# A change to a kernel

A Trainium2 kernel in raw Bass. Each change is traced through the code before it is run; then its result is given, and at the end why.

## The inputs

The reference program's inputs, by name, type and shape:

~~~text
x: float32 [6250, 256]
src: int32 [200000]
dst: int32 [200000]
L0_gnn_W: float32 [256, 256]
L0_gnn_a_l: float32 [1, 4, 64]
L0_gnn_a_r: float32 [1, 4, 64]
L0_mix_Wqkv: float32 [1536, 256]
L0_mix_Wout: float32 [256, 512]
L0_mix_bout: float32 [256]
L0_ffn_gate_w: float32 [256, 8]
L0_ffn_gate_b: float32 [8]
L0_ffn_w1: float32 [8, 256, 1024]
L0_ffn_b1: float32 [8, 1024]
L0_ffn_w2: float32 [8, 1024, 256]
L0_ffn_b2: float32 [8, 256]
~~~

## The kernel

This version passes the check below. Parts that the changes do not touch are left out, as marked.

~~~python
from contextlib import ExitStack
import concourse.bass as bass
from concourse import mybir
F32 = mybir.dt.float32
I32 = mybir.dt.int32
BF16 = mybir.dt.bfloat16
ALU = mybir.AluOpType
ACT = mybir.ActivationFunctionType
AX = mybir.AxisListType.X
RMAX = bass.bass_isa.ReduceOp.max
ds = bass.ds
P = 128
NODES, D, EDGES = 6250, 256, 200000
HEADS, HD = 4, 64
MH, INNER = 8, 512
EXPERTS, FF = 8, 1024
CAP = -(-5 * NODES // (4 * EXPERTS))
ALPHA, EPS = 0.2, 1e-5
NT = -(-NODES // P)
CT = 7
CH = NT // CT
LAST = NODES - (NT - 1) * P
KC = D // P
ROW = D + HEADS
# ... lines 25 to 45 left out
PRIME = 16
def setup_consts(nc, m):
    ctx = ExitStack()
    with ctx:
# ... lines 50 to 52 left out
        def _(pool):
            nc.gpsimd.memset(m.ident[:, :], 0.0).then_inc(made, 1)
            nc.gpsimd.memset(m.ones[:, :], 1.0)
            nc.gpsimd.memset(m.tri[:, :], 1.0).then_inc(made, 1)
            nc.gpsimd.memset(m.zeros[:, :], 0.0)
            nc.gpsimd.iota(m.lane[:, :], [[0, 1]], base=0, channel_multiplier=1)
            nc.gpsimd.iota(m.iota[:, :], [[1, P]], base=0, channel_multiplier=0,
                           allow_small_or_imprecise_dtypes=True)
            nc.gpsimd.iota(m.iota_row[:, :], [[1, STEPS + HOTS]], base=0, channel_multiplier=0,
                           allow_small_or_imprecise_dtypes=True)
            pool.wait_ge(made, 2)
            nc.gpsimd.affine_select(out=m.ident[:, :], in_=m.ident[:, :], compare_op=ALU.not_equal, fill=1.0,
# ... lines 65 to 95 stand in the diff
        top = sb("n_top", [P, HEADS])
        psx, psh = m.ps[0:2], m.ps[2:4]
# ... lines 98 to 185 stand in the diff
            nc.vector.scalar_tensor_tensor(out=hl[:, :, 4:8], in0=hl[:, :, 4:8], scalar=ALPHA, in1=hl[:, :, 4:8],
                                           op0=ALU.mult, op1=ALU.max).then_inc(link_v, 1)
            dve.wait_ge(link_v, total + 2)
            parts = m.src_parts[:, :].rearrange("p (v s) -> p v s", s=PARTS)
            for s in range(PARTS):
                nc.vector.tensor_copy(parts[:, :, s], m.hlr[:, :]).then_inc(link_v, 1)
                dve.wait_ge(link_v, total + 3 + 2 * s)
                if s < PARTS - 1:
                    nc.vector.tensor_tensor(m.hlr[:, :], m.hlr[:, :], parts[:, :, s], ALU.subtract).then_inc(link_v, 1)
# ... lines 195 to 241 stand in the diff
    ctx = ExitStack()
    with ctx:
        sem = lambda n: ctx.enter_context(nc.semaphore(n))
        sb = lambda n, s, d=F32: ctx.enter_context(nc.sbuf_tensor(n, s, d))
        loaded, stage_done, turned = sem("s_load"), sem("s_stage"), sem("s_turn")
        keys = [sb("s_keys0", [P, COLS]), sb("s_keys1", [P, COLS])]
        src_sb, dst_sb = keys[1][:, :].bitcast(I32), sb("s_dst", [P, COLS], I32)
        bits = sb("s_bits", [P, 8], I32)
        sign = sb("s_sign", [P, 8])
        turn = sb("s_turns", [P, 8])
# ... lines 252 to 264 left out
        w_in, w_turned, w_copied, w_ready = sem("k_win"), sem("k_wturn"), sem("k_wcopy"), sem("k_wready")
# ... lines 266 to 268 left out
        xk_ok, kv_ok, v_read, k_read, scale_ok, ks_ok, dots_ok = (
            sem(f"k_{n}") for n in ("xk", "kv", "vread", "kread", "scale", "ks", "dots"))
# ... lines 271 to 275 left out
        var = [sb(f"k_var{q}", [P, 2 * MH]) for q in range(2)]
# ... lines 277 to 279 left out
        m_in, m_made, m_taken, cleared = sem("k_min"), sem("k_mmade"), sem("k_mtaken"), sem("k_clr")
        xs_ok, mixed, based = sem("k_xs"), sem("k_mixed"), sem("k_based")
# ... lines 282 to 290 left out
        def done_kv(n, per=1):
            return n * per + (PRIME + per)
# ... lines 293 to 297 left out
        def _(pool):
            pool.sem_inc(scale_ok, PRIME)
            pool.sem_inc(ks_ok, PRIME)
            nc.gpsimd.memset(ks[1][:, :], 0.0)
            nc.gpsimd.memset(v_sb[1][:, :], 0.0).then_inc(cleared, 1)
            nc.gpsimd.memset(power[:, :], -0.5).then_inc(scale_ok, 1)
            pool.wait_ge(scale_ok, PRIME + 1)
            with pool.Fori(0, KVT // 2) as g:
                for q in range(2):
# ... lines 307 to 309 left out
                    pool.sem_inc(m.held, 1)
                    link = n * 3 + (PRIME + 2)
                    nc.gpsimd.tensor_scalar(var[q][:, :], var[q][:, :], 1.0 / HD, EPS, ALU.mult,
                                            ALU.add).then_inc(scale_ok, 1)
                    pool.wait_ge(scale_ok, link)
                    nc.gpsimd.tensor_tensor(scale[:, :], var[q][:, :], power[:, :], ALU.pow).then_inc(scale_ok, 1)
                    pool.wait_ge(scale_ok, link + 1)
                    nc.gpsimd.tensor_tensor(scale[:, 0:MH], scale[:, 0:MH], scale[:, MH:2 * MH],
                                            ALU.mult).then_inc(scale_ok, 1)
                    pool.wait_ge(scale_ok, link + 2)
                    pool.wait_ge(dots_ok, done_kv(n - 2))
                    nc.gpsimd.tensor_tensor(heads(ks[q][:, :]), heads(k_sb[q][:, :]),
                                            scale[:, 0:MH].unsqueeze(2).to_broadcast([P, MH, HD]),
                                            ALU.mult).then_inc(ks_ok, 1)
            pool.wait_ge(k_read, done_kv(KVT - 1))
            nc.gpsimd.memset(dots_sb, 0.0).then_inc(cleared, 1)
# ... lines 326 to 328 left out
        def _(act):
            for s in (xk_ok, v_read, k_read):
                act.sem_inc(s, PRIME)
            for q in range(4):
                act.wait_ge(w_turned, q + 1)
                nc.scalar.activation(w_kv[:, :, 2 * q * P:2 * (q + 1) * P],
                                     m.ps[q][:, :].rearrange("p (k f) -> p k f", k=KC), ACT.Copy).then_inc(w_copied, 1)
            nc.scalar.activation(xk[0][:, :], m.xt_all[:, 0:D], ACT.Copy).then_inc(xk_ok, 1)
            with act.Fori(0, KVT // 2) as g:
                for q in range(2):
                    n = g * 2 + q
                    act.wait_ge(kv_ok, done_kv(n - 1, 2))
                    act.sem_inc(m.held, 1)
                    nc.scalar.activation(xk[1 - q][:, :], m.xt_all[:, ds((n + 1) * D, D)], ACT.Copy).then_inc(xk_ok, 1)
# ... lines 343 to 352 left out
            act.wait_ge(cleared, 2)
# ... lines 354 to 366 left out
            for s in (xs_ok, based):
                act.sem_inc(s, PRIME)
            nc.scalar.activation(xk[0][:, :], m.xt_all[:, 0:D], ACT.Copy).then_inc(xs_ok, 1)
            with act.Fori(0, KVT // 2) as g:
                for q in range(2):
                    n = g * 2 + q
                    act.wait_ge(mixed, done_kv(n - 1))
                    act.sem_inc(m.held, 1)
                    nc.scalar.activation(xk[1 - q][:, :], m.xt_all[:, ds((n + 1) * D, D)], ACT.Copy).then_inc(xs_ok, 1)
                    act.wait_ge(mixed, done_kv(n))
                    act.sem_inc(m.held, 1)
                    nc.scalar.activation(m.xt_all[:, ds(n * D, D)], m.ps[4 + q][:, 0:D], ACT.Copy).then_inc(based, 1)
        @block.sync
        def _(sp):
            sp.dma_start(w_nat[:, :, :], Wqkv[INNER:3 * INNER, :].rearrange("(j p) c -> p j c", p=P)).then_inc(w_in, 16)
# ... lines 382 to 391 left out
        def _(dve):
            done = [0]
            cur = [0]
            def then(ins):
                ins.then_inc(stage_done, 1)
                done[0] += 1
                dve.wait_ge(stage_done, done[0])
# ... lines 399 to 422 left out
            nc.vector.tensor_reduce(w_mean[:, :], wv, AX, ALU.add).then_inc(w_ready, 1)
            dve.wait_ge(w_ready, 1)
            nc.vector.tensor_scalar(w_mean[:, :], w_mean[:, :], 1.0 / HD, None, ALU.mult).then_inc(w_ready, 1)
# ... lines 426 to 500 left out
            dve.wait_ge(stage_done, done[0])
# ... lines 502 to 512 left out
        def _(pe):
            pe.sem_inc(kv_ok, PRIME)
            pe.sem_inc(dots_ok, PRIME - 1)
            pe.wait_ge(w_in, 16)
# ... lines 517 to 524 left out
            def dots(n, q):
                pe.wait_ge(ks_ok, done_kv(n))
                for j in range(INNER // P):
                    ins = nc.tensor.matmul(ps_dots[:, j * P:(j + 1) * P], v_sb[q][:, j * P:(j + 1) * P],
                                           ks[q][:, j * P:(j + 1) * P], start=False, stop=False)
                ins.then_inc(dots_ok, 1)
            def project(n, q, bank, column, read, last_use):
                pe.wait_ge(xk_ok, done_kv(n))
                pe.wait_ge(read, done_kv(last_use))
                for k in range(KC):
                    ins = nc.tensor.matmul(bank[:, :], xk[q][:, k * P:(k + 1) * P], w_kv[:, k, column:column + INNER],
                                           start=k == 0, stop=k == KC - 1)
                ins.then_inc(kv_ok, 1)
# ... lines 538 to 566 left out
            def mix(first, until):
                with pe.Fori(first, until) as g:
                    for q in range(2):
                        n = g * 2 + q
                        pe.wait_ge(xs_ok, done_kv(n))
# ... lines 572 to 578 left out
            pe.sem_inc(mixed, PRIME)
            pe.wait_ge(cleared, 1)
# ... lines 581 to 607 left out
def attention_steps(nc, m):
    ctx = ExitStack()
    with ctx:
        sem = lambda n: ctx.enter_context(nc.semaphore(n))
        sb = lambda n, s, d=F32: ctx.enter_context(nc.sbuf_tensor(n, s, d))
        tile_base = sb("e_base", [P, NT + 1])
        index_ok = sem("e_index")
        landed = [sem(f"e_land{r}") for r in range(RING)]
        arrived = sem("e_arrived")
        rows = sb("e_rows", [P, RING * GT * ROW])
        index = [sb(f"e_index{r}", [P, GT], I32) for r in range(RING)]
        rel_ok, hot_ok, turned_ok, back_ok, src_ok = (sem(f"e_{n}") for n in ("rel", "hot", "turned", "back", "src"))
        link_s, raw_ok, exp_ok, msg_ok, summed, taken = (sem(f"e_{n}") for n in
# ... lines 621 to 630 left out
        def done(n, per=1):
            return n * per + (PRIME + per)
        @block.sync
        def _(sp):
            with sp.Fori(0, GROUPS // RING) as n:
                for s in range(RING):
                    sp.wait_ge(landed[s], (n + 1) * (16 * GT))
                    sp.sem_inc(arrived, 1)
            sp.sem_inc(arrived, AHEAD)
        @block.gpsimd
        def _(pool):
            with pool.Fori(0, GROUPS // RING) as n:
                for s in range(RING):
                    need = pool.value_load(m.needed[0:1, ds(n * RING + s, 1)], min_val=0, max_val=STEPS)
                    pool.wait_ge(msg_ok, need * 2 + PRIME)
                    nc.gpsimd.tensor_copy(index[s][:, :],
                                          m.dst_of[:, ds((n * RING + s) * GT, GT)]).then_inc(index_ok, 1)
                    pool.wait_ge(index_ok, n * RING + (s + 1))
                    pool.sem_inc(m.held, 1)
# ... lines 650 to 656 left out
        def _(dve):
            for s in (rel_ok, hot_ok, link_s, raw_ok, msg_ok, taken):
                dve.sem_inc(s, PRIME)
            nc.vector.tensor_scalar(tile_base[:, :], m.iota[:, 0:NT + 1], float(P), None, ALU.mult).then_inc(rel_ok, 1)
# ... lines 661 to 664 left out
            def one_hot(n, b, i, buf):
                dve.wait_ge(hot_ok, done(n - 1))
                nc.vector.tensor_scalar(rel[:, :], m.src_of[:, ds(i * GT, GT)], tile_base[:, ds(b, 1)], None,
                                        ALU.subtract).then_inc(rel_ok, 1)
                dve.wait_ge(rel_ok, done(n) + 1)
                dve.wait_ge(summed, done(n - HOTS))
# ... lines 671 to 674 left out
            def logits(n, part):
                dve.wait_ge(src_ok, done(n))
                dve.wait_ge(exp_ok, done(n - 1))
                nc.vector.tensor_reduce(vals[:, :, :], by_value, AX, ALU.add).then_inc(link_s, 1)
                dve.wait_ge(link_s, n * 3 + (PRIME + 1))
                nc.vector.tensor_tensor(raw[:, :, :], part[:, :, D:ROW], vals[:, :, 0:HEADS], ALU.add).then_inc(link_s, 1)
                dve.wait_ge(link_s, n * 3 + (PRIME + 2))
                nc.vector.scalar_tensor_tensor(out=raw[:, :, :], in0=raw[:, :, :], scalar=ALPHA, in1=raw[:, :, :],
                                               op0=ALU.mult, op1=ALU.max).then_inc(link_s, 1)
# ... lines 684 to 690 left out
            def messages(n, part, buf):
                dve.wait_ge(exp_ok, done(n))
                for h in range(2):
                    t = slice(h * HT, (h + 1) * HT)
                    nc.vector.tensor_tensor(msg[:, buf, t, 0:D].rearrange("p t (h d) -> p t h d", h=HEADS),
                                            part[:, t, 0:D].rearrange("p t (h d) -> p t h d", h=HEADS),
                                            msg[:, buf, t, D:ROW].unsqueeze(3).to_broadcast([P, HT, HEADS, HD]),
                                            ALU.mult).then_inc(msg_ok, 1)
            def take(n, b, buf):
                dve.wait_ge(summed, done(n))
                dve.wait_ge(taken, done(n - 1))
                nc.vector.tensor_tensor(m.acc[:, ds(b * ROW, ROW)], m.acc[:, ds(b * ROW, ROW)], ps_out[buf][:, 0:ROW],
                                        ALU.add).then_inc(taken, 1)
# ... lines 704 to 725 left out
        def _(act):
            for s in (back_ok, exp_ok):
                act.sem_inc(s, PRIME)
            def back(n):
                act.wait_ge(src_ok, done(n - 1))
                for h in range(2):
                    act.wait_ge(turned_ok, n * 2 + (PRIME + h + 1))
                    nc.scalar.activation(hot_tr[:, h * HT * P:(h + 1) * HT * P], ps_hot[h][:, :],
                                         ACT.Copy).then_inc(back_ok, 1)
            def exponentials(n, buf):
                act.wait_ge(raw_ok, done(n))
                act.wait_ge(summed, done(n - 2))
                nc.scalar.activation(msg[:, buf, :, D:ROW], raw[:, :, :], ACT.Exp).then_inc(exp_ok, 1)
# ... lines 739 to 747 left out
        def _(pe):
            for s in (turned_ok, src_ok, summed):
                pe.sem_inc(s, PRIME - 1 if s is summed else PRIME)
# ... lines 751 to 754 left out
            def turn(n, buf):
                pe.wait_ge(hot_ok, done(n))
                pe.wait_ge(back_ok, done(n - 1, 2))
                for h in range(2):
                    for t in range(HT):
                        at = (h * HT + t) * P
                        ins = nc.tensor.transpose(ps_hot[h][:, t * P:(t + 1) * P], hot[:, buf, at:at + P],
                                                  m.ident[:, :])
                    ins.then_inc(turned_ok, 1)
            def look_up(n, b):
                pe.wait_ge(back_ok, done(n, 2))
                pe.wait_ge(raw_ok, done(n - 1))
                w = 2 * HEADS * PARTS
                for t in range(GT):
                    ins = nc.tensor.matmul(ps_src[:, t * w:(t + 1) * w], hot_tr[:, t * P:(t + 1) * P],
                                           m.src_parts[:, ds(b * w, w)], start=True, stop=True)
                ins.then_inc(src_ok, 1)
            def sums(n, hot_buf, buf):
                pe.wait_ge(taken, done(n - 2))
                for h in range(2):
                    pe.wait_ge(msg_ok, n * 2 + (PRIME + h + 1))
                    for t in range(h * HT, (h + 1) * HT):
                        ins = nc.tensor.matmul(ps_out[buf][:, 0:ROW], hot[:, hot_buf, t * P:(t + 1) * P],
                                               msg[:, buf, t, :], start=t == 0, stop=t == GT - 1)
                ins.then_inc(summed, 1)
# ... lines 780 to 782 left out
            with pe.Fori(0, STEPS // PASS) as g:
# ... lines 784 to 788 left out
def sum_and_route(nc, m, gate_w, gate_b, w1, w2, slots):
    ctx = ExitStack()
    with ctx:
        sem = lambda n: ctx.enter_context(nc.semaphore(n))
        sb = lambda n, s, d=F32: ctx.enter_context(nc.sbuf_tensor(n, s, d))
        w_in, early = sem("m_win"), sem("m_early")
        g_w = sb("m_gw", [P, KC, EXPERTS])
        g_row = sb("m_grow", [1, EXPERTS])
        sum_ok, var_ok, std_ok, xn_ok = (sem(f"m_{n}") for n in ("sum", "var", "std", "xn"))
        den = sb("m_den", [P, CT, HEADS])
        stats = sb("m_stats", [P, CT, 6])
        mv = sb("m_mv", [P, CT, 2])
        var, std, rstd = (sb(f"m_{n}sb", [P, CT]) for n in ("var", "std", "rstd"))
        xn = [sb(f"m_xn{q}", [P, CT, D]) for q in range(2)]
        xt_ok, xts_ok, lg_ok = sem("m_xt"), sem("m_xts"), sem("m_lg")
        xts = sb("m_xtsb", [P, CT, D])
        pick_ok, exp_ok, count_ok, place_ok = (sem(f"m_{n}") for n in ("pick", "exp", "count", "place"))
        wide_of = lambda n: sb(n, [P, CT, EXPERTS])
        high, pick, wide, excess, counted = (wide_of(f"m_{n}") for n in ("high", "picksb", "wide", "excess", "counted"))
        peak, first, prob, pos, kept, base, seat = (sb(f"m_{n}", [P, CT]) for n in
                                                    ("peak", "first", "prob", "pos", "kept", "base", "seat"))
        order = sb("m_order", [P, EXPERTS])
        real = sb("m_real", [P, 1])
        carry = sb("m_carry", [P, EXPERTS])
        tot = sb("m_tot", [P, EXPERTS])
        idx = [sb(f"m_idx{q}", [P, CT], I32) for q in range(2)]
        sent, gone = [sem(f"m_sent{q}") for q in range(2)], sem("m_gone")
        lg = [m.ps[4 + q][:, 0:CT * EXPERTS].rearrange("p (t e) -> p t e", e=EXPERTS) for q in range(2)]
        SUMS, PICKS, PLACES = 6, 6, 10
        upto, whole = (m.ps[6 + i][:, 0:CT * EXPERTS].rearrange("p (t e) -> p t e", e=EXPERTS) for i in range(2))
# ... lines 819 to 829 stand in the diff
            sp.dma_start(g_row[:, :], gate_b.rearrange("(a n) -> a n", a=1)).then_inc(w_in, 16)
            for q in range(2):
                load_expert(sp, m, w1, w2, q, q, early)
            sp.sem_inc(gone, PRIME)
            with sp.Fori(0, CH // 2) as pair:
                for q in range(2):
                    sp.wait_ge(sent[q], (pair + 1) * (16 * CT))
                    sp.sem_inc(gone, 1)
            sp.wait_ge(early, 64)
        @block.tensor
        def _(pe):
# ... lines 841 to 847 stand in the diff
                        pe.wait_ge(xts_ok, g * CT + (PRIME + t - 1))
                        for k in range(KC):
                            last = nc.tensor.transpose(m.ps[2 + t % 2][:, k * P:(k + 1) * P],
                                                       xn[q][:, t, k * P:(k + 1) * P], m.ident[:, :])
                        last.then_inc(xt_ok, 1)
                    if t >= 1:
                        pe.wait_ge(xts_ok, g * CT + (PRIME + t))
                        for k in range(KC):
                            nc.tensor.matmul(lg[q][:, t - 1, :], xts[:, t - 1, k * P:(k + 1) * P], g_w[:, k, :],
                                             start=k == 0, stop=False)
                        last = nc.tensor.matmul(lg[q][:, t - 1, :], m.ones[0:1, :], g_row[0:1, :], start=False, stop=True)
                last.then_inc(lg_ok, 1)
                pe.wait_ge(pick_ok, done(g, PICKS))
                pe.wait_ge(place_ok, done(g - 1, PLACES))
                nc.tensor.matmul(upto[:, :, :], m.tri[:, :], pick[:, :, :], start=True, stop=False)
                for t in range(1, CT):
                    nc.tensor.matmul(upto[:, t:CT, :], m.ones[:, :], pick[:, 0:CT - t, :], start=False, stop=False)
                nc.tensor.matmul(upto[:, :, :], m.ident[:, :], carry[:, :].unsqueeze(1).to_broadcast([P, CT, EXPERTS]),
                                 start=False, stop=True)
                nc.tensor.matmul(whole[:, :, :], m.ones[:, :], pick[:, :, :], start=True, stop=True).then_inc(count_ok, 1)
            chunks(pe, chunk)
        @block.scalar
        def _(act):
            for s in (std_ok, xts_ok, exp_ok):
                act.sem_inc(s, PRIME)
# ... lines 873 to 879 stand in the diff
                    nc.scalar.activation(xts[:, t, :], m.ps[2 + t % 2][:, 0:D], ACT.Copy).then_inc(xts_ok, 1)
                if more:
                    deviations(g + 1)
                act.wait_ge(pick_ok, done(g, PICKS))
# ... lines 884 to 893 stand in the diff
                dve.sem_inc(s, PRIME)
            wide3 = lambda a: a[:, :].unsqueeze(2).to_broadcast([P, CT, EXPERTS])
            order3 = order[:, :].unsqueeze(1).to_broadcast([P, CT, EXPERTS])
            def stage(semaphore, g, per):
                count = [0]
                def then(ins):
                    ins.then_inc(semaphore, 1)
                    count[0] += 1
                    dve.wait_ge(semaphore, g * per + (PRIME + count[0]))
                return then
            def sums(g):
                then = stage(sum_ok, g, SUMS)
                acc = m.acc[:, ds(g * CT * ROW, CT * ROW)].rearrange("p (t c) -> p t c", c=ROW)
                then(nc.vector.tensor_scalar(den[:, :, :], acc[:, :, D:ROW], 1e-37, None, ALU.max))
                then(nc.vector.reciprocal(den[:, :, :], den[:, :, :]))
                then(nc.vector.tensor_tensor(acc[:, :, 0:D].rearrange("p t (h d) -> p t h d", h=HEADS),
                                             acc[:, :, 0:D].rearrange("p t (h d) -> p t h d", h=HEADS),
                                             den[:, :, :].unsqueeze(3).to_broadcast([P, CT, HEADS, HD]), ALU.mult))
                then(nc.vector.tensor_tensor(acc[:, :, 0:D], acc[:, :, 0:D],
                                             m.xt_all[:, ds(g * CT * D, CT * D)].rearrange("p (t c) -> p t c", c=D),
                                             ALU.add))
                dve.sem_inc(m.held, 1)
                for t in range(CT):
                    last = nc.vector.bn_stats(stats[:, t, :], m.acc[:, ds((g * CT + t) * ROW, D)])
                then(last)
                dve.sem_inc(m.held, 1)
                for t in range(CT):
                    last = nc.vector.bn_aggr(mv[:, t, :], stats[:, t, :])
                then(last)
                nc.vector.tensor_scalar(var[:, :], mv[:, :, 1], EPS, None, ALU.add).then_inc(var_ok, 1)
            def norm(g, q):
                dve.wait_ge(std_ok, done(g))
                nc.vector.reciprocal(rstd[:, :], std[:, :]).then_inc(xn_ok, 1)
                dve.wait_ge(xn_ok, g * (CT + 1) + (PRIME + 1))
                dve.wait_ge(gone, done(g - 2))
                for t in range(CT):
                    nc.vector.tensor_scalar(xn[q][:, t, :], m.acc[:, ds((g * CT + t) * ROW, D)], mv[:, t, 0:1],
                                            rstd[:, t:t + 1], ALU.subtract, ALU.mult).then_inc(xn_ok, 1)
            def picks(g, q, last=False):
                then = stage(pick_ok, g, PICKS)
                dve.wait_ge(lg_ok, done(g))
                then(nc.vector.tensor_reduce(peak[:, :], lg[q], AX, ALU.max))
                then(nc.vector.tensor_tensor(high[:, :, :], lg[q], wide3(peak), ALU.is_equal))
                then(nc.vector.tensor_tensor(high[:, :, :], high[:, :, :], order3, ALU.mult))
# ... lines 938 to 941 left out
                else:
                    nc.vector.tensor_tensor(pick[:, 0:CT - 1, :], order3[:, 0:CT - 1, :],
                                            wide3(first)[:, 0:CT - 1, :], ALU.is_equal)
                    then(nc.vector.scalar_tensor_tensor(
                        out=pick[:, CT - 1, :], in0=order[:, :], scalar=first[:, CT - 1:CT],
                        in1=real[:, 0:1].to_broadcast([P, EXPERTS]), op0=ALU.is_equal, op1=ALU.mult))
            def places(g, q, last=False):
                then = stage(place_ok, g, PLACES)
                at = ds(g * CT, CT)
                dve.wait_ge(exp_ok, done(g))
                then(nc.vector.tensor_reduce(prob[:, :], excess[:, :, :], AX, ALU.add))
                nc.vector.reciprocal(prob[:, :], prob[:, :])
                dve.wait_ge(count_ok, done(g))
                nc.vector.tensor_reduce(tot[:, :], whole.rearrange("p t e -> p e t"), AX, ALU.add)
                then(nc.vector.tensor_tensor(counted[:, :, :], upto, pick[:, :, :], ALU.mult))
                nc.vector.tensor_tensor(carry[:, :], carry[:, :], tot[:, :], ALU.add)
                then(nc.vector.tensor_reduce(pos[:, :], counted[:, :, :], AX, ALU.add))
                if not last:
                    then(nc.vector.tensor_scalar(kept[:, :], pos[:, :], float(CAP), None, ALU.is_le))
                else:
                    nc.vector.tensor_scalar(seat[:, :], pos[:, :], 1.0, None, ALU.is_ge)
                    then(nc.vector.tensor_scalar(kept[:, :], pos[:, :], float(CAP), None, ALU.is_le))
                    nc.vector.tensor_tensor(kept[:, :], kept[:, :], seat[:, :], ALU.mult).then_inc(sum_ok, 1)
                    dve.wait_ge(sum_ok, CH * SUMS + PRIME + 1)
                nc.vector.tensor_scalar(base[:, :], first[:, :], float(-CAP), float(CAP * EXPERTS - 1) + 1e6, ALU.mult,
                                        ALU.add)
                nc.vector.tensor_scalar(seat[:, :], pos[:, :], float(CAP), 1.0, ALU.min, ALU.max)
                then(nc.vector.tensor_tensor(m.weight[:, at], prob[:, :], kept[:, :], ALU.mult))
                then(nc.vector.scalar_tensor_tensor(out=base[:, :], in0=kept[:, :], scalar=-1e6, in1=base[:, :],
                                                    op0=ALU.mult, op1=ALU.add))
                then(nc.vector.tensor_tensor(idx[q][:, :], base[:, :], pos[:, :], ALU.add))
                then(nc.vector.scalar_tensor_tensor(out=seat[:, :], in0=first[:, :], scalar=float(-CAP), in1=seat[:, :],
                                                    op0=ALU.mult, op1=ALU.add))
                then(nc.vector.tensor_scalar(seat[:, :], seat[:, :], float(CAP * EXPERTS - 1), None, ALU.add))
                dve.sem_inc(m.held, 1)
                then(nc.vector.tensor_copy(m.from_slot[:, at], seat[:, :]))
            nc.vector.memset(carry[:, :], 0.0)
            nc.vector.tensor_scalar(order[:, :], m.iota[:, 0:EXPERTS], -1.0, float(EXPERTS), ALU.mult, ALU.add)
            nc.vector.tensor_scalar(real[:, :], m.lane[:, :], float(LAST), None, ALU.is_lt)
            sums(0)
            norm(0, 0)
            with dve.Fori(0, CH // 2) as pair:
                for q in range(2):
                    g = pair * 2 + q
                    sums(g + 1)
                    picks(g, q)
                    norm(g + 1, 1 - q)
                    places(g, q)
            picks(CH - 1, 0, last=True)
# ... lines 991 to 997 stand in the diff
                    nc.gpsimd.indirect_dma_start(
                        out=slots, out_offset=bass.IndirectOffsetOnAxis(ap=idx[q][:, t:t + 1], axis=0),
                        in_=xn[q][:, t, :], in_offset=None, bounds_check=EXPERTS * CAP - 1,
                        oob_is_err=False).then_inc(sent[q], 16)
            chunks(pool, chunk)
            for q in range(2):
                pool.wait_ge(sent[q], 16 * CT * ((CH + 1 - q) // 2))
def load_expert(sp, m, w1, w2, e, q, loaded):
    sp.dma_start(m.w1_sb[q][:, :, :], w1[ds(e, 1), :, :].rearrange("e (k p) f -> p (e k) f", p=P)).then_inc(loaded, 16)
    sp.dma_start(m.w2_sb[q][:, :, :], w2[ds(e, 1), :, :].rearrange("e (f p) d -> p (e f) d", p=P)).then_inc(loaded, 16)
def experts(nc, m, slots, w1, b1, w2, b2, results):
    ctx = ExitStack()
    with ctx:
        sem = lambda n: ctx.enter_context(nc.semaphore(n))
        sb = lambda n, s, d=F32: ctx.enter_context(nc.sbuf_tensor(n, s, d))
# ... lines 1013 to 1018 left out
        b_in, b_turned, b_ok = sem("f_bin"), sem("f_bturn"), sem("f_bok")
        loaded = [sem(f"f_load{q}") for q in range(2)]
        stored = [sem(f"f_store{q}") for q in range(2)]
        turned, turned_ok, mid, mid_ok, y_ok, y_out = (sem(f"f_{n}") for n in
# ... lines 1023 to 1034 left out
        def _(sp):
            def load_rows(e, q):
                sp.dma_start(rows[q][:, 0:FULL, :], slots[ds(e * CAP, FULL * P), :].rearrange(
                    "(j p) d -> p j d", p=P)).then_inc(loaded[q], 16)
                sp.dma_start(rows[q][0:TAIL, FULL, :], slots[ds(e * CAP + FULL * P, TAIL), :]).then_inc(loaded[q], 16)
            def store(e, q):
                sp.wait_ge(y_out, e * ST + (PRIME + ST))
                sp.dma_start(results[ds(e * CAP, FULL * P), :].rearrange("(j p) d -> p j d", p=P),
                             y_sb[q][:, 0:FULL, :]).then_inc(stored[q], 16)
                sp.dma_start(results[ds(e * CAP + FULL * P, TAIL), :],
                             y_sb[q][0:TAIL, FULL, :]).then_inc(stored[q], 16)
            for q in range(2):
                sp.sem_inc(stored[q], PRIME)
                sp.sem_inc(loaded[q], 32)
# ... lines 1049 to 1051 left out
            with sp.Fori(0, PAIRS - 1) as pair:
                for q in range(2):
                    e = pair * 2 + q
# ... lines 1055 to 1057 left out
                    store(e, q)
            for q in range(2):
                store(EXPERTS - 2 + q, q)
# ... lines 1061 to 1063 left out
        def _(pe):
            pe.sem_inc(y_ok, PRIME)
# ... lines 1066 to 1072 left out
            def expert(pair, q, turn_next):
# ... lines 1074 to 1083 left out
                if turn_next:
                    pe.wait_ge(loaded[1 - q], (pair + q) * 64 + 64)
# ... lines 1086 to 1109 left out
        def _(act):
            act.sem_inc(mid_ok, PRIME)
            act.wait_ge(b_turned, 1)
            nc.scalar.activation(b1_t[:, :], m.ps[2][:, 0:EXPERTS * FT], ACT.Copy).then_inc(b_ok, 1)
            act.wait_ge(b_ok, 1)
            with act.Fori(0, EXPERTS) as e:
                act.wait_ge(y_ok, e * ST + PRIME)
                for s, (at, w) in enumerate(halves):
                    for f in range(FT):
                        n = s * FT + f
                        act.wait_ge(mid, e * MIDS + (n + 1))
                        act.sem_inc(m.held, 1)
                        nc.scalar.activation(hidden[:, f, at:at + w], m.ps[2 + n % 4][:, 0:w], ACT.Relu,
                                             bias=b1_t[:, ds(e * FT + f, 1)]).then_inc(mid_ok, 1)
        @block.vector
        def _(dve):
            for s in (turned_ok, y_out):
                dve.sem_inc(s, PRIME)
# ... lines 1128 to 1133 left out
            def expert(pair, q, turn_next):
                e = pair * 2 + q
                dve.wait_ge(stored[q], pair * 32 + PRIME)
# ... lines 1137 to 1149 left out
def combine(nc, m, results, out):
    ctx = ExitStack()
    with ctx:
        sem = lambda n: ctx.enter_context(nc.semaphore(n))
        sb = lambda n, s, d=F32: ctx.enter_context(nc.sbuf_tensor(n, s, d))
        FMAX = 3.4028234e38
        landed = [[sem(f"o_land{q}{t}") for t in range(CT)] for q in range(2)]
        idx_ok, weighed, link_v, added, left = (sem(f"o_{n}") for n in ("idx", "weighed", "link", "added", "left"))
# ... lines 1158 to 1183 left out
        def _(dve):
            LINKS = 3
            for g in range(CH):
# ... lines 1187 to 1190 left out
                nc.vector.tensor_scalar(below[:, :, :], y[q][:, :, :], -FMAX, -1e4, ALU.is_lt,
                                        ALU.mult).then_inc(link_v, 1)
                dve.wait_ge(link_v, g * LINKS + 1)
                nc.vector.tensor_tensor(safe[:, :, :], safe[:, :, :], below[:, :, :], ALU.add).then_inc(link_v, 1)
                dve.wait_ge(link_v, g * LINKS + 2)
                nc.vector.copy_predicated(safe[:, :, :], finite[:, :, :], y[q][:, :, :]).then_inc(link_v, 1)
                dve.wait_ge(link_v, g * LINKS + 3)
                x = m.x_sum[:, g * CT:(g + 1) * CT, 0:D]
                nc.vector.tensor_tensor(x, x, safe[:, :, :], ALU.add).then_inc(added, 1)
                dve.wait_ge(added, g + 1)
        @block.sync
        def _(sp):
# ... lines 1203 to 1210 left out
            sp.wait_ge(left, 16 * (CH + 1))
class Memory:
    def __init__(self, nc, ctx):
        def sb(n, s, d=F32):
            return ctx.enter_context(nc.sbuf_tensor(n, s, d))
# ... lines 1216 to 1233 left out
        self.ps = [ctx.enter_context(nc.psum_tensor(f"ps{i}", [P, 512], F32)) for i in range(8)]
        self.held = ctx.enter_context(nc.semaphore("held"))
def gps_layer(nc, x, src, dst, W, a_l, a_r, Wqkv, Wout, bout, gate_w, gate_b, w1, b1, w2, b2, out):
    table = nc.dram_tensor("node_table", [NT * P, ROW], F32).ap()
# ... lines 1238 to 1242 left out
        m.table = table
# ... lines 1244 to 1274 left out
~~~

## The check

Each version is built for the chip and then run in the instruction-level simulator with its race detector on. The run must end, and the outputs must be finite and agree with the reference within bounds. A version can fail by a data race, a semaphore race, a deadlock, NaN or inf, wrong values, a read of memory that it has not written, or a refusal by the build. The simulator fills memory that was never written with NaN and refuses most reads of bytes that still belong to an earlier tile.

## Change 1, to the kernel above

~~~diff
--- before.py
+++ after.py
@@ -65,31 +65,34 @@
                                     base=0, pattern=[[-1, P]], channel_multiplier=1)
             nc.gpsimd.affine_select(out=m.tri[:, :], in_=m.tri[:, :], compare_op=ALU.is_ge, fill=0.0,
                                     base=0, pattern=[[1, P]], channel_multiplier=-1)
+def chunks(eng, step):
+    with eng.Fori(0, CH // 2) as pair:
+        for q in range(2):
+            step(pair * 2 + q, q, True)
+    step(CH - 1, 0, False)
 def node_rows(nc, m, x, W, a_l, a_r, slots):
     ctx = ExitStack()
     with ctx:
         sem = lambda n: ctx.enter_context(nc.semaphore(n))
         sb = lambda n, s, d=F32: ctx.enter_context(nc.sbuf_tensor(n, s, d))
         x_in = [sem(f"n_x{g}") for g in range(CH)]
-        w_in, a_in = sem("n_w"), sem("n_a")
-        link_v, var_ok, std_ok = sem("n_link"), sem("n_var"), sem("n_std")
+        x_ready, w_in, a_in, padded, zeroed = sem("n_xready"), sem("n_w"), sem("n_a"), sem("n_pad"), sem("n_zero")
+        measured, var_ok, std_ok = sem("n_meas"), sem("n_var"), sem("n_std")
         xn_ok, xt_ok, xs_ok, saved = sem("n_xn"), sem("n_xt"), sem("n_xs"), sem("n_saved")
         h_ok, h_copied, cleared = sem("n_h"), sem("n_hc"), sem("n_clr")
-        mulled, row_ok, row_out, zeroed = sem("n_mul"), sem("n_row"), sem("n_out"), sem("n_zero")
+        link_v, row_ok, row_out = sem("n_link"), sem("n_row"), sem("n_out")
         hr_max, all_max = sem("n_hrmax"), sem("n_allmax")
-        padded = sem("n_pad")
         w_sb = sb("n_wsb", [P, KC, D])
         x_all = m.x_all
         a_sb = sb("n_asb", [P, 2, D])
         stats = sb("n_stats", [P, CT, 6])
         mv = sb("n_mv", [P, CT, 2])
-        std = sb("n_stdsb", [P, CT])
-        rstd = sb("n_rstd", [P, CT])
+        var, std, rstd = (sb(f"n_{n}sb", [P, CT]) for n in ("var", "std", "rstd"))
         xn = sb("n_xnsb", [P, CT, D])
         xs = sb("n_xssb", [P, CT, D])
         hc = sb("n_hcsb", [P, CT, D])
         mask = sb("n_mask", [P, CT, D], I32)
-        row = sb("n_rowsb", [P, CT, ROW])
+        row = [sb(f"n_row{q}", [P, CT, ROW]) for q in range(2)]
         prod = sb("n_prod", [P, CT, 2, D])
         zrow = sb("n_zrow", [P, 2048])
         peak = sb("n_peak", [P, HEADS])
@@ -98,88 +101,103 @@
         zw = slots.shape[0] * D // P
         slots_flat = slots.rearrange("s d -> (s d)").rearrange("(p f) -> p f", p=P)
         nz = -(-zw // 2048)
+        MEASURES, NORMS, LINKS = 2, CT + 1, 4
         block = ctx.enter_context(nc.Block())
+        def done(g, per=1):
+            return g * per + (PRIME + per)
         @block.sync
         def _(sp):
             xt = x[0:(NT - 1) * P, :].rearrange("(t p) c -> p t c", p=P)
             sp.dma_start(w_sb[:, :, :], W.rearrange("(k p) f -> p k f", p=P)).then_inc(w_in, 16)
-            sp.wait_ge(padded, 1)
             for g in range(CH):
                 n = CT if g < CH - 1 else CT - 1
                 dst = x_all[:, g * CT * D:(g * CT + n) * D].rearrange("p (t c) -> p t c", c=D)
                 sp.dma_start(dst, xt[:, g * CT:g * CT + n, :]).then_inc(x_in[g], 16)
+                if g == 0:
+                    sp.dma_start(a_sb[:, 0, :], a_l.rearrange("o h d -> o (h d)").to_broadcast([P, D])).then_inc(a_in, 16)
+                    sp.dma_start(a_sb[:, 1, :], a_r.rearrange("o h d -> o (h d)").to_broadcast([P, D])).then_inc(a_in, 16)
+            sp.wait_ge(padded, 1)
             sp.dma_start(x_all[0:LAST, (NT - 1) * D:NT * D], x[(NT - 1) * P:NODES, :]).then_inc(x_in[CH - 1], 16)
-            sp.dma_start(a_sb[:, 0, :], a_l.rearrange("o h d -> o (h d)").to_broadcast([P, D])).then_inc(a_in, 16)
-            sp.dma_start(a_sb[:, 1, :], a_r.rearrange("o h d -> o (h d)").to_broadcast([P, D])).then_inc(a_in, 16)
+            sp.sem_inc(x_ready, PRIME)
+            for g in range(CH):
+                sp.wait_ge(x_in[g], 16 if g < CH - 1 else 32)
+                sp.sem_inc(x_ready, 1)
             sp.wait_ge(padded, 2)
             for k in range(nz):
                 w = min(2048, zw - k * 2048)
                 sp.dma_start(slots_flat[:, k * 2048:k * 2048 + w], zrow[:, 0:w]).then_inc(zeroed, 16)
+            sp.sem_inc(row_out, PRIME)
             table = m.table.rearrange("(t p) c -> p t c", p=P)
-            with sp.Fori(0, CH) as g:
-                sp.wait_ge(row_ok, g + 1)
-                sp.dma_start(table[:, ds(g * CT, CT), :], row[:, :, :]).then_inc(row_out, 16)
-            sp.wait_ge(row_out, 16 * CH)
+            def store(g, q, more):
+                sp.wait_ge(row_ok, done(g))
+                sp.dma_start(table[:, ds(g * CT, CT), :], row[q][:, :, :]).then_inc(row_out, 16)
+            chunks(sp, store)
+            sp.wait_ge(row_out, PRIME + 16 * CH)
             sp.wait_ge(zeroed, 16 * nz)
         @block.vector
         def _(dve):
-            n = [0]
-            def link(ins):
-                n[0] += 1
-                ins.then_inc(link_v, 1)
+            for s in (measured, var_ok, xn_ok, link_v, row_ok):
+                dve.sem_inc(s, PRIME)
             nc.vector.memset(x_all[:, (NT - 1) * D:(NT + 1) * D], 0.0).then_inc(padded, 1)
             nc.vector.memset(m.hlr[:, NT * 8:(NT + 1) * 8], 0.0)
             nc.vector.memset(m.xt_all[:, NT * D:(NT + 2) * D], 0.0)
             nc.vector.memset(zrow[:, :], 0.0).then_inc(padded, 1)
-            dve.wait_ge(a_in, 32)
-            LINKS = 7
-            for q in range(CH):
-                dve.wait_ge(x_in[q], 16 if q < CH - 1 else 32)
-            with dve.Fori(0, CH) as g:
-                base = g * LINKS
+            def measure(g):
+                dve.wait_ge(x_ready, done(g))
+                dve.sem_inc(m.held, 1)
                 for k in range(CT):
                     last = nc.vector.bn_stats(stats[:, k, :], x_all[:, ds((g * CT + k) * D, D)])
-                last.then_inc(link_v, 1)
-                dve.wait_ge(link_v, base + 1)
+                last.then_inc(measured, 1)
+                dve.wait_ge(measured, g * MEASURES + (PRIME + 1))
                 dve.sem_inc(m.held, 1)
                 for k in range(CT):
                     last = nc.vector.bn_aggr(mv[:, k, :], stats[:, k, :])
-                last.then_inc(link_v, 1)
-                dve.wait_ge(link_v, base + 2)
-                nc.vector.tensor_scalar(rstd[:, :], mv[:, :, 1], EPS, None, ALU.add).then_inc(var_ok, 1)
-                dve.wait_ge(std_ok, g + 1)
-                nc.vector.reciprocal(rstd[:, :], std[:, :]).then_inc(link_v, 1)
-                dve.wait_ge(link_v, base + 3)
-                dve.wait_ge(xt_ok, g * CT)
+                last.then_inc(measured, 1)
+                dve.wait_ge(measured, g * MEASURES + (PRIME + 2))
+                nc.vector.tensor_scalar(var[:, :], mv[:, :, 1], EPS, None, ALU.add).then_inc(var_ok, 1)
+            def norm(g):
+                dve.wait_ge(std_ok, done(g))
+                nc.vector.reciprocal(rstd[:, :], std[:, :]).then_inc(xn_ok, 1)
+                dve.wait_ge(xn_ok, g * NORMS + (PRIME + 1))
+                dve.wait_ge(xt_ok, g * CT + PRIME)
                 for k in range(CT):
                     nc.vector.tensor_scalar(xn[:, k, :], x_all[:, ds((g * CT + k) * D, D)], mv[:, k, 0:1],
                                             rstd[:, k:k + 1], ALU.subtract, ALU.mult).then_inc(xn_ok, 1)
-                dve.wait_ge(h_copied, (g + 1) * CT)
+            def chunk(g, q, more):
+                if more:
+                    measure(g + 1)
+                dve.wait_ge(h_copied, done(g, CT))
                 nc.vector.tensor_tensor(mask[:, :, :], hc[:, :, :], hc[:, :, :], ALU.is_equal).then_inc(link_v, 1)
-                dve.wait_ge(link_v, base + 4)
-                dve.wait_ge(cleared, g + 1)
+                dve.wait_ge(link_v, g * LINKS + (PRIME + 1))
+                dve.wait_ge(cleared, done(g))
                 dve.sem_inc(m.held, 1)
-                nc.vector.copy_predicated(row[:, :, 0:D], mask[:, :, :], hc[:, :, :]).then_inc(link_v, 1)
-                dve.wait_ge(link_v, base + 5)
-                nc.vector.tensor_tensor(prod[:, :, 0, :], row[:, :, 0:D],
-                                        a_sb[:, 0:1, :].to_broadcast([P, CT, D]), ALU.mult)
-                nc.vector.tensor_tensor(prod[:, :, 1, :], row[:, :, 0:D],
-                                        a_sb[:, 1:2, :].to_broadcast([P, CT, D]), ALU.mult).then_inc(link_v, 1)
-                dve.wait_ge(link_v, base + 6)
+                nc.vector.copy_predicated(row[q][:, :, 0:D], mask[:, :, :], hc[:, :, :]).then_inc(link_v, 1)
+                if more:
+                    norm(g + 1)
+                dve.wait_ge(link_v, g * LINKS + (PRIME + 2))
+                for s in range(2):
+                    last = nc.vector.tensor_tensor(prod[:, :, s, :], row[q][:, :, 0:D],
+                                                   a_sb[:, s:s + 1, :].to_broadcast([P, CT, D]), ALU.mult)
+                last.then_inc(link_v, 1)
+                dve.wait_ge(link_v, g * LINKS + (PRIME + 3))
                 logits = m.hlr[:, ds(g * CT * 8, CT * 8)].rearrange("p (t c) -> p t c", c=8)
                 for s in range(2):
                     last = nc.vector.tensor_reduce(logits[:, :, 4 * s:4 * s + 4],
                                                    prod[:, :, s, :].rearrange("p t (h d) -> p t h d", h=HEADS),
                                                    AX, ALU.add)
                 last.then_inc(link_v, 1)
-                dve.wait_ge(link_v, base + 7)
+                dve.wait_ge(link_v, g * LINKS + (PRIME + 4))
                 dve.sem_inc(m.held, 1)
-                nc.vector.tensor_copy(row[:, :, D:ROW], logits[:, :, 4:8]).then_inc(row_ok, 1)
+                nc.vector.tensor_copy(row[q][:, :, D:ROW], logits[:, :, 4:8]).then_inc(row_ok, 1)
+            measure(0)
+            norm(0)
+            dve.wait_ge(a_in, 32)
+            chunks(dve, chunk)
             hl = m.hlr[:, 0:NT * 8].rearrange("p (t c) -> p t c", c=8)
             nc.vector.tensor_reduce(peak[:, :], hl[:, :, 4:8].rearrange("p t h -> p h t"), AX,
                                     ALU.max).then_inc(hr_max, 1)
             dve.wait_ge(all_max, 1)
-            total = LINKS * CH
+            total = LINKS * CH + PRIME
             nc.vector.tensor_tensor(hl[:, :, 4:8], hl[:, :, 0:4],
                                     top[:, :].unsqueeze(1).to_broadcast([P, NT, HEADS]), ALU.add).then_inc(link_v, 1)
             dve.wait_ge(link_v, total + 1)
@@ -195,47 +213,61 @@
                     dve.wait_ge(link_v, total + 4 + 2 * s)
         @block.scalar
         def _(act):
-            with act.Fori(0, CH) as g:
-                act.wait_ge(var_ok, g + 1)
-                nc.scalar.activation(std[:, :], rstd[:, :], ACT.Sqrt).then_inc(std_ok, 1)
+            for s in (std_ok, xs_ok, h_copied):
+                act.sem_inc(s, PRIME)
+            def deviations(g):
+                act.wait_ge(var_ok, done(g))
+                nc.scalar.activation(std[:, :], var[:, :], ACT.Sqrt).then_inc(std_ok, 1)
+            def take_h(k, g):
+                act.wait_ge(h_ok, g * CT + (PRIME + k + 1))
+                nc.scalar.activation(hc[:, k, :], psh[k % 2][:, 0:D], ACT.Copy).then_inc(h_copied, 1)
+            def chunk(g, q, more):
                 for k in range(CT):
-                    act.wait_ge(xt_ok, g * CT + k + 1)
-                    act.wait_ge(h_ok, g * CT)
-                    act.wait_ge(saved, g)
+                    act.wait_ge(xt_ok, g * CT + (PRIME + k + 1))
+                    act.wait_ge(h_ok, g * CT + PRIME)
+                    act.wait_ge(saved, done(g - 1))
                     nc.scalar.activation(xs[:, k, :], psx[k % 2][:, 0:D], ACT.Copy).then_inc(xs_ok, 1)
                     if k >= 1:
-                        act.wait_ge(h_ok, g * CT + k)
-                        nc.scalar.activation(hc[:, k - 1, :], psh[(k - 1) % 2][:, 0:D], ACT.Copy).then_inc(h_copied, 1)
-                act.wait_ge(h_ok, g * CT + CT)
-                nc.scalar.activation(hc[:, CT - 1, :], psh[(CT - 1) % 2][:, 0:D], ACT.Copy).then_inc(h_copied, 1)
+                        take_h(k - 1, g)
+                take_h(CT - 1, g)
+                if more:
+                    deviations(g + 1)
+            deviations(0)
+            chunks(act, chunk)
         @block.tensor
         def _(pe):
+            for s in (xt_ok, h_ok):
+                pe.sem_inc(s, PRIME)
             pe.wait_ge(w_in, 16)
-            with pe.Fori(0, CH) as g:
+            def chunk(g, q, more):
                 for k in range(CT + 1):
                     if k < CT:
-                        pe.wait_ge(xn_ok, g * CT + k + 1)
-                        pe.wait_ge(xs_ok, g * CT + max(k - 1, 0))
+                        pe.wait_ge(xn_ok, g * NORMS + (PRIME + k + 2))
+                        pe.wait_ge(xs_ok, g * CT + (PRIME + k - 1))
                         for c in range(KC):
                             last = nc.tensor.transpose(psx[k % 2][:, c * P:(c + 1) * P], xn[:, k, c * P:(c + 1) * P],
                                                        m.ident[:, :])
                         last.then_inc(xt_ok, 1)
                     if k >= 1:
-                        pe.wait_ge(xs_ok, g * CT + k)
-                        pe.wait_ge(h_copied, g * CT + max(k - 2, 0))
+                        pe.wait_ge(xs_ok, g * CT + (PRIME + k))
+                        pe.wait_ge(h_copied, g * CT + (PRIME + k - 2))
                         for c in range(KC):
                             last = nc.tensor.matmul(psh[(k - 1) % 2][:, 0:D], xs[:, k - 1, c * P:(c + 1) * P],
                                                     w_sb[:, c, :], start=c == 0, stop=c == KC - 1)
                         last.then_inc(h_ok, 1)
+            chunks(pe, chunk)
         @block.gpsimd
         def _(pool):
-            with pool.Fori(0, CH) as g:
-                pool.wait_ge(row_out, 16 * g)
+            for s in (saved, cleared):
+                pool.sem_inc(s, PRIME)
+            def chunk(g, q, more):
+                pool.wait_ge(row_out, (g - 1) * 16 + PRIME)
                 pool.sem_inc(m.held, 1)
-                nc.gpsimd.memset(row[:, :, 0:D], 0.0).then_inc(cleared, 1)
-                pool.wait_ge(xs_ok, (g + 1) * CT)
+                nc.gpsimd.memset(row[q][:, :, 0:D], 0.0).then_inc(cleared, 1)
+                pool.wait_ge(xs_ok, done(g, CT))
                 nc.gpsimd.tensor_copy(m.xt_all[:, ds(g * CT * D, CT * D)],
                                       xs[:, :, :].rearrange("p t c -> p (t c)")).then_inc(saved, 1)
+            chunks(pool, chunk)
             pool.wait_ge(hr_max, 1)
             nc.gpsimd.partition_all_reduce(top[:, :], peak[:, :], P, RMAX).then_inc(all_max, 1)
 def edge_sort(nc, m, src, dst, Wqkv, Wout, bout):
@@ -819,11 +851,6 @@
         block = ctx.enter_context(nc.Block())
         def done(g, per=1):
             return g * per + (PRIME + per)
-        def chunks(eng, step):
-            with eng.Fori(0, CH // 2) as pair:
-                for q in range(2):
-                    step(pair * 2 + q, q)
-            step(CH - 1, 0)
         @block.sync
         def _(sp):
             sp.dma_start(g_w[:, :, :], gate_w.rearrange("(k p) e -> p k e", p=P)).then_inc(w_in, 16)
@@ -841,7 +868,7 @@
             for s in (xt_ok, lg_ok, count_ok):
                 pe.sem_inc(s, PRIME)
             pe.wait_ge(w_in, 32)
-            def chunk(g, q):
+            def chunk(g, q, more):
                 for t in range(CT + 1):
                     if t < CT:
                         pe.wait_ge(xn_ok, g * (CT + 1) + (PRIME + t + 2))
@@ -873,7 +900,7 @@
             def deviations(g):
                 act.wait_ge(var_ok, done(g))
                 nc.scalar.activation(std[:, :], var[:, :], ACT.Sqrt).then_inc(std_ok, 1)
-            def chunk(g, q, more=True):
+            def chunk(g, q, more):
                 for t in range(CT):
                     act.wait_ge(xt_ok, g * CT + (PRIME + t + 1))
                     act.wait_ge(lg_ok, done(g - 1))
@@ -884,10 +911,7 @@
                 act.wait_ge(place_ok, done(g - 1, PLACES))
                 nc.scalar.activation(excess[:, :, :], wide[:, :, :], ACT.Exp).then_inc(exp_ok, 1)
             deviations(0)
-            with act.Fori(0, CH // 2) as pair:
-                for q in range(2):
-                    chunk(pair * 2 + q, q)
-            chunk(CH - 1, 0, more=False)
+            chunks(act, chunk)
         @block.vector
         def _(dve):
             for s in (sum_ok, var_ok, xn_ok, pick_ok, place_ok):
@@ -991,7 +1015,7 @@
             places(CH - 1, 0, last=True)
         @block.gpsimd
         def _(pool):
-            def chunk(g, q):
+            def chunk(g, q, more):
                 pool.wait_ge(place_ok, done(g, PLACES))
                 pool.sem_inc(m.held, 1)
                 for t in range(CT):
~~~

### Trace

1. The diff in order:
- `chunks` moves to module level and passes a third argument `more`.
- `node_rows` semaphores: `x_ready` and `measured` are new, `mulled` goes.
- Buffers: `var` is split from `rstd`, and `row` becomes `row[0]`, `row[1]`.
- SP: `a_l` and `a_r` load earlier, `padded` is waited later, `x_ready` counts groups, `row_out` is primed by 16, and stores go through `chunks`.
- DVE: split into `measure`, `norm` and `chunk`, with group g+1 measured and normalised inside chunk g. LINKS drops from 7 to 4.
- ACT: `deviations` and `take_h`, primed semaphores. PE: primed waits on `psx` and `psh`.
- Pool: the memset of `row[q]` waits for `(g - 1) * 16 + PRIME`.
- `sum_and_route`: signatures, and ACT uses `chunks`.

2. Trip counts. NT = 49, CT = 7, CH = 7. `chunks` gives g = 0..5 with q = 0,1,0,1,0,1, then g = 6 with q = 0 and `more` False. `measure` and `norm` therefore cover 0..6 once each, and so does `deviations`. In `sum_and_route`, ACT gets the same calls as before.

3. Loads. `x_in[6]` receives two DMAs and is waited at 32, their total. The tail DMA writes tile 48 after `padded` reaches 1, and the other group-6 DMA writes tiles 42 to 47. `x_ready` reaches 17 after group 0 and 23 after group 6, matching `done(g)`. `a_in` is waited at its total, 32.

4. Could `psx` be overwritten early? At k = 0 PE waits `xs_ok >= 7g + 15`, one short of all earlier copies, and `psx[0]` also held k = 6 of the previous chunk. PE itself had already waited at that chunk's k = 7 for `xs_ok >= 7(g-1) + 23 = 7g + 16`. That wait closes it.

5. Could `psh` be overwritten early? At k = 1 the wait is `h_copied >= 7g + 15`, while `psh[0]` held the previous chunk's last product. PE waited at k = 0 on `xn_ok` from `norm(g)`. DVE issued that norm after `dve.wait_ge(h_copied, done(g, CT))` of chunk g-1, which is 7(g-1) + 23 = 7g + 16. All seven copies had landed. At k = 2 the wait is 7g + 16 and at k = 3 it is 7g + 17, each covering its bank.

6. DVE and ACT scratch. `xn_ok` gains 8 per group: the reciprocal gives 8g + 17, and PE's k = 0 wait is 8g + 18, so the counts agree. `norm(g)` waits `xt_ok >= 7g + 16`, all transposes of the earlier group. `var` is rewritten by `measure(g+1)` after `std_ok` of g was waited, so the Sqrt has read it. `std` for g+1 is written after `var_ok` of g+1, which follows DVE's wait for the reciprocal of g. `mv` is rewritten after DVE waits for `bn_stats`, issued behind `norm(g)` on the strict FIFO queue. `hc` of g+1 is written only after `norm(g+1)`, queued behind `copy_predicated` of g; the wait on the reciprocal's `xn_ok` lies between them.

7. `xs` and deadlock. ACT's write of group g waits `saved >= g + 16` and `h_ok >= 7g + 16`, so pool and PE have read group g-1. For g = 0 every primed wait is met. `deviations(g+1)` waits only for `measure(g+1)`, issued before DVE's `h_copied` wait, so no cycle appears. The link counts are 4g + 17 to 4g + 20. After the loop the total is 28 + 16 = 44, which equals `total`.

8. `row[q]` and `row_out`. SP executes `sp.sem_inc(row_out, PRIME)` and then, per chunk, `sp.wait_ge(row_ok, done(g))` and a DMA with `.then_inc(row_out, 16)`. Pool's waits are 0 at g = 0, 16 at g = 1, 32 at g = 2, 48 at g = 3 and 96 at g = 6. The intention is that store g-2 is complete before `row[q]` is cleared. Is the count exclusive to that store?

9. What holds store 1 back? It needs `row_ok >= 18`. DVE chunk 1 needs `cleared >= 18`, and pool's memset at g = 1 needs `row_out >= 16`, which the priming alone supplies. No line makes SP or DVE wait for store 0. Both stores, from `row[0]` and `row[1]`, can be in flight on the same semaphore. The old kernel had pool wait for `16 * g` before each clear, so only one store was ever in flight.

10. At g = 2 the wait is for 32 = 16 + 16. Store 0 may have delivered 10 and store 1 may have delivered 6, which meets the wait. The Trainium skill's DMA page, on why a semaphore goes up by 16, says a DMA's engines finish independently and that two DMAs sharing a semaphore can satisfy a wait before the first has landed. It also says completion is not FIFO per issuing engine. So being on one SP queue does not make the 32 mean store 0.

11. Consequence. Pool could then run `memset(row[q][:, :, 0:D], 0.0)` on `row[0]` while store 0 still reads it. The pattern repeats: at g = 3 stores 1 and 2 compete, and at g = 6 stores 4 and 5. No other pool wait covers it, since `xs_ok` does not follow from a store. SP's final wait, 16 + 112, is a total and is sound.

12. Other sites. `sent[q]` in `sum_and_route` is kept per parity, and `zeroed` is waited only at its total. The second `row` adds 7 * 260 * 4 = 7280 bytes per partition and `var` 28. The full allocation is left out, so no total can be formed. The operands keep the same engines and dtypes, with no pool access to PSUM.

13. Weighing. Bank, scratch and loop counts close. The open fault is the wait on `row_out` at g = 2 that store 0 and store 1 can both meet. It is structural, visible to an ordering check whatever the timing, and the unordered clear of `row[0]` follows from it. The forecast is a semaphore race, with a data race on `row` as the second reading.

Verdict before the run: it fails with a semaphore race (chance of passing: 8 in 100).

### Result

The version failed with a semaphore race.

~~~text
SemaphoreRace: SP (I-144) increments semaphore 126:n_out from 32 to 48 and is not ordered after Pool (I-988)'s wait for it >= 32, which can be met by SP (I-132) (incremented it to 32) and also by this update: on hardware the wait may pass after either.
~~~

## Trying a fix

Step 10 found this fault: Pool (I-988)'s wait for `n_out` >= 32 is chunk 2's. SP (I-132) is store 0, reaching 32; SP (I-144) is store 1, 32 to 48. A repair must give each `row[q]` its own store count.

~~~diff
--- before.py
+++ after.py
@@ -81,5 +81,6 @@
         xn_ok, xt_ok, xs_ok, saved = sem("n_xn"), sem("n_xt"), sem("n_xs"), sem("n_saved")
         h_ok, h_copied, cleared = sem("n_h"), sem("n_hc"), sem("n_clr")
-        link_v, row_ok, row_out = sem("n_link"), sem("n_row"), sem("n_out")
+        link_v, row_ok = sem("n_link"), sem("n_row")
+        row_out = [sem(f"n_out{q}") for q in range(2)]
         hr_max, all_max = sem("n_hrmax"), sem("n_allmax")
         w_sb = sb("n_wsb", [P, KC, D])
@@ -127,11 +128,11 @@
                 w = min(2048, zw - k * 2048)
                 sp.dma_start(slots_flat[:, k * 2048:k * 2048 + w], zrow[:, 0:w]).then_inc(zeroed, 16)
-            sp.sem_inc(row_out, PRIME)
             table = m.table.rearrange("(t p) c -> p t c", p=P)
             def store(g, q, more):
                 sp.wait_ge(row_ok, done(g))
-                sp.dma_start(table[:, ds(g * CT, CT), :], row[q][:, :, :]).then_inc(row_out, 16)
+                sp.dma_start(table[:, ds(g * CT, CT), :], row[q][:, :, :]).then_inc(row_out[q], 16)
             chunks(sp, store)
-            sp.wait_ge(row_out, PRIME + 16 * CH)
+            for q in range(2):
+                sp.wait_ge(row_out[q], 16 * ((CH + 1 - q) // 2))
             sp.wait_ge(zeroed, 16 * nz)
         @block.vector
@@ -262,5 +263,5 @@
                 pool.sem_inc(s, PRIME)
             def chunk(g, q, more):
-                pool.wait_ge(row_out, (g - 1) * 16 + PRIME)
+                pool.wait_ge(row_out[q], (g - q) * 8)
                 pool.sem_inc(m.held, 1)
                 nc.gpsimd.memset(row[q][:, :, 0:D], 0.0).then_inc(cleared, 1)
~~~

Pool's waits become 0, 16, 32 and 48 on `row_out[0]` and 0, 16 and 32 on `row_out[1]`. Store g+2 needs the clear behind Pool's wait for store g, so no later store can stand in. The final totals are 64 and 48. One more semaphore is taken, and a fault in later code could have been hidden, but the printed bank and scratch waits close. A pass is likely. Chance of passing: 87 in 100.

The patched version passed the check.

The pass confirms that the patch cures the fault: the clear of `row[q]` still waits only for the store two chunks back, so both buffers and the overlap of stores stay. Nothing of the change is given up; `row_out` needs no priming now, because `(g - q) * 8` starts at 0. The patched version was not run on a chip. "A repair must give each `row[q]` its own store count" is too strong: SP waiting for store g-1 before issuing store g would also do, at the cost of that overlap.

## Why change 1 failed

An intermediate count identifies a DMA only if every increment that the wait does not count is ordered after the wait, or after the increments that the wait counts. Store 1's increments are ordered after neither. This rests on the Trainium skill's DMA page: up to 16 engines finish independently, so two DMAs can fill the count together. Before the change, `pool.wait_ge(row_out, 16 * g)` held the single `row` until every earlier store had finished. A chip is exposed too: Pool could clear `row[0]` while store 0 reads it, corrupting the node table (not run).

The trace in hindsight. The forecast was right, by the real cause. Step 9 decided it, showing that nothing holds store 1 behind store 0; steps 8 and 10 gave the wait and a split that meets it early.

The result settles the question at the end of step 8: the count is not exclusive to store 0. The overwrite of `row[0]` in step 11 was not reported and remains a consequence read from the code; the patched version closes it with the per-parity wait. Step 12's space question rested on left-out allocations; the patched version keeps the second `row` and was built.

To carry over. When a buffer written out by DMA is doubled and the reuse wait is relaxed by one store, check whether the next store can be in flight on the same semaphore before the older one has finished. If it can, the intermediate count does not identify the older store.
